# A change to a kernel

A Trainium2 kernel in raw Bass. Each change is traced through the code before it is run; then its result is given, and at the end why.

## The inputs

The reference program's inputs, by name, type and shape:

~~~text
x: float32 [16, 256, 512]
ctx_512: float32 [16, 256, 256]
fside_BxSxS_0: float32 [16, 256, 256]
L0_xattn_a_ln1_g: float32 [512]
L0_xattn_a_ln1_b: float32 [512]
L0_xattn_a_ln2_g: float32 [256]
L0_xattn_a_ln2_b: float32 [256]
L0_xattn_a_Wq: float32 [512, 512]
L0_xattn_a_bq: float32 [512]
L0_xattn_a_Wk: float32 [256, 512]
L0_xattn_a_bk: float32 [512]
L0_xattn_a_Wv: float32 [256, 512]
L0_xattn_a_bv: float32 [512]
L0_xattn_a_Wo: float32 [512, 512]
L0_xattn_a_bo: float32 [512]
L0_xattn_v_ln1_g: float32 [512]
L0_xattn_v_ln1_b: float32 [512]
L0_xattn_v_ln2_g: float32 [256]
L0_xattn_v_ln2_b: float32 [256]
L0_xattn_v_Wq: float32 [512, 512]
L0_xattn_v_bq: float32 [512]
L0_xattn_v_Wk: float32 [256, 512]
L0_xattn_v_bk: float32 [512]
L0_xattn_v_Wv: float32 [256, 512]
L0_xattn_v_bv: float32 [512]
L0_xattn_v_Wo: float32 [512, 512]
L0_xattn_v_bo: float32 [512]
L0_xattn_ln_g: float32 [512]
L0_xattn_ln_b: float32 [512]
L0_xattn_fc_W: float32 [512, 512]
L0_xattn_fc_b: float32 [512]
~~~

## The kernel

This version passes the check below. Parts that the changes do not touch are left out, as marked.

~~~python
from contextlib import ExitStack
import concourse.bass as bass
from concourse import mybir
F32 = mybir.dt.float32
F32R = mybir.dt.float32r
ALU = mybir.AluOpType
ACT = mybir.ActivationFunctionType
AX_X = mybir.AxisListType.X
P = 128
EPS = 1e-5
MODS = ("a", "v")
VECTORS = [((m, n), f"L0_xattn_{MODS[m]}_{n}") for m in (0, 1) for n in ("ln1_g", "ln2_g", "ln2_b", "bq", "bk", "bv")]
VECTORS += [(n, f"L0_xattn_{n}") for n in ("ln_g", "ln_b")]
def build(nc, a):
    B, S, D = a["x"].shape
    D2 = a["ctx_512"].shape[2]
    E = a["L0_xattn_a_Wq"].shape[1]
    DC, EC, D2C = D // P, E // P, D2 // P
    T = S // P
    TILES = 2 * T
    PAIRS = B // 2
    ROWS = TILES * P
    SCALE = float(E) ** -0.5
# ... lines 24 to 28 left out
    def par(m, name):
        return a[f"L0_xattn_{MODS[m]}_{name}"]
    ctx = ExitStack()
    with ctx:
        def sb(name, shape, dt=F32, stack=ctx):
            return stack.enter_context(nc.sbuf_tensor(name, shape, dt))
        def sem(name):
            return ctx.enter_context(nc.semaphore(name))
        prod = [ctx.enter_context(nc.psum_tensor(f"prod{k}", [P, 512], F32)) for k in range(4)]
        turn = [ctx.enter_context(nc.psum_tensor(f"turn{k}", [P, 512], F32)) for k in range(4)]
# ... lines 39 to 50 left out
        u_col = sb("u_col", [P, 2, D2C])
        w_row = sb("w_row", [P, 2, D])
        r0 = sb("r0", [P, TILES, 2])
        r0_scratch = sb("r0_scratch", [P, 2, D2C + EC])
        one_128th = sb("one_128th", [P, 1])
        minus_half = sb("minus_half", [P, TILES])
# ... lines 57 to 77 left out
        x_res = sb("x_res", [P, TILES, D])
        z1 = sb("z1", [P, TILES, D])
        z2 = sb("z2", [P, 2, TILES, D2])
        probs = sb("probs", [P, 2, 2, T, S])
        y = sb("y", [P, TILES, D])
        yn = sb("yn", [P, 2, D])
        first = ExitStack()
        WqT = [sb(f"WqT{m}", [P, EC, D], stack=first) for m in (0, 1)]
        w_diag = sb("w_diag", [P, 2, DC, P], stack=first)
        vec_rows = sb("vec_rows", [64, P], stack=first)
        w_scratch = sb("w_scratch", [P, D2 + 1], stack=first)
        norm_rows = sb("norm_rows", [P, 2, 2 * D + 2 * D2 + 1], stack=first)
        M_scaled = sb("M_scaled", [P, 2, DC, D2], stack=first)
        WkT = [sb(f"WkT{m}", [P, EC, D2 + 1], stack=first) for m in (0, 1)]
        first.close()
        z2r_hi = sb("z2r_hi", [P, 2, TILES, D2], F32R)
        z2r_lo = sb("z2r_lo", [P, 2, TILES, D2], F32R)
        z1T_hi = sb("z1T_hi", [P, DC, ROWS], F32R)
        z1T_lo = sb("z1T_lo", [P, DC, ROWS], F32R)
        z2T_hi = sb("z2T_hi", [P, 2, D2C, ROWS], F32R)
        z2T_lo = sb("z2T_lo", [P, 2, D2C, ROWS], F32R)
        tT_hi = sb("tT_hi", [P, 2, D2C, ROWS], F32R)
        tT_lo = sb("tT_lo", [P, 2, D2C, ROWS], F32R)
        second = ExitStack()
        bo_v = sb("bo_v", [P, D], stack=second)
        b2_rows = sb("b2_rows", [P, 2, D2], stack=second)
        scratch = sb("scratch", [P, D2], stack=second)
        fcW_b = sb("fcW_b", [P, DC, D], stack=second)
        Wo = [sb(f"Wo{m}", [P, EC, D], stack=second) for m in (0, 1)]
        second.close()
        WvT = [x_res[:, 2 * m:2 * m + 2, :].rearrange("p n d -> p (n d)").rearrange("p (c e) -> p c e", c=EC)
               for m in (0, 1)]
        fcW = y
        WA_scaled_sb = yn
        WqT_b1 = probs[:].rearrange("p b m t s -> p (b m t s)").rearrange("p (c e) -> p c e", c=EC)
        cT_hi = sb("cT_hi", [P, 2, 2, D2C, S], F32R)
        cT_lo = sb("cT_lo", [P, 2, 2, D2C, S], F32R)
        share_hi = sb("share_hi", [P, 4, 512], F32R)
        share_lo = sb("share_lo", [P, 4, 512], F32R)
        vec_at, NVEC = {}, 0
        for key, name in VECTORS:
            vec_at[key] = (NVEC, a[name].shape[0] // P)
            NVEC += vec_at[key][1]
        def vec_cols(key):
            at, c = vec_at[key]
            return vec[:, at:at + c]
        def col(kind, m, k0=0, k1=4):
            at = (kind * 2 + m) * 4
            return cols[:, at + k0:at + k1]
        r0_cols = cols[:, 32:34]
        u_b2 = cols[:, 34:36]
        G1S, BQ, W, BV = range(4)
        b1_row, g1_row = [[norm_rows[:, m, k * D:(k + 1) * D] for m in (0, 1)] for k in (0, 1)]
        g2_row = [norm_rows[:, m, 2 * D:2 * D + D2] for m in (0, 1)]
        b2_one_row = [norm_rows[:, m, 2 * D + D2:2 * D + 2 * D2 + 1] for m in (0, 1)]
        ld = {k: sem(k + "_loaded") for k in ("vec", "WqT1", "WkT0", "WkT1", "WvT0", "WvT1", "Wo0", "Wo1", "b2_rows", "fc_b",
                                              "fcW", "norm_rows0", "norm_rows1", "rows")}
        ld["WqT0"] = [sem("WqT0_left_loaded"), sem("WqT0_right_loaded")]
# ... lines 136 to 141 left out
        g1s_ready = sem("g1s_ready")
        products = sem("products")
        sums = sem("sums")
        bq_cols = sem("bq_cols")
        w_dots = sem("w_dots")
        diag_ready = sem("diag_ready")
        r0_parts = sem("r0_parts")
        r0_full = sem("r0_full")
        r0_ready = sem("r0_ready")
# ... lines 151 to 156 left out
        M_full = sem("M_full")
# ... lines 158 to 161 left out
        u_full = sem("u_full")
        u_ready = sem("u_ready")
# ... lines 164 to 188 left out
        zc_full, zc_hi, zc_lo = sem("zc_full"), sem("zc_hi"), sem("zc_lo")
# ... lines 190 to 214 left out
        def wait(eng, s, pair, per, n):
            v = pair * per + n
            if not isinstance(v, int) or v > 0:
                eng.wait_ge(s, v)
        def passes(hi_l, lo_l, hi_r, lo_r):
            return ((hi_l, hi_r), (hi_l, lo_r), (lo_l, hi_r))
        def steps(program):
            def run(eng):
                program(-1, False, True, True)
                program(0, True, True, True)
                with eng.Fori(1, PAIRS - 2) as i:
                    program(i, True, True, True)
                program(PAIRS - 2, True, True, False)
                program(PAIRS - 1, True, False, False)
            return run
        block = ctx.enter_context(nc.Block())
        @block.sync
        def _(sp):
            def load_x(p):
                for b in (0, 1):
                    sp.dma_start(x_in[:, b * T:(b + 1) * T, :].rearrange("p t d -> p (t d)"),
                                 x_rows[p, :, b, :]).then_inc(x_loaded, 16)
            def load_ctx(p, m):
                sp.dma_start(z2[:, m, :, :].rearrange("p (b t) d -> p b (t d)", b=2),
                             ctx_rows[m][p, :, :, :]).then_inc(ctx_loaded[m], 16)
            def load_res(p):
                for b in (0, 1):
                    sp.dma_start(x_res[:, b * T:(b + 1) * T, :].rearrange("p t d -> p (t d)"),
                                 x_rows[p, :, b, :]).then_inc(res_loaded, 16)
            def weight(dst, src, s):
                sp.dma_start(dst[:], src.rearrange("(c p) n -> p c n", p=P)).then_inc(s, 16)
            def row(dst, src, s):
                sp.dma_start(dst, src[None, :].to_broadcast([P, src.shape[0]])).then_inc(s, 16)
            sp.dma_start(vec_rows[0:NVEC, :], a["vectors"]).then_inc(ld["vec"], 16)
            weight(WkT[0], a["WkT0"], ld["WkT0"])
# ... lines 250 to 272 left out
            def body(i, back, front, norms):
                X, Y, Z = i, i + 1, i + 2
# ... lines 275 to 308 left out
        def _(pe):
            def mm(out, l, r, start, stop):
                return nc.tensor.matmul(out, l, r, start=start, stop=stop)
# ... lines 312 to 314 left out
            for m in (0, 1):
                pe.wait_ge(ld[f"WkT{m}"], 16)
                for j in range(DC):
                    k = m * DC + j
                    if j % 2 == 0 and j // 2 < len(ld[f"WqT{m}"]):
                        pe.wait_ge(ld[f"WqT{m}"][j // 2], 16)
                    if k >= 4:
                        pe.wait_ge(M_scaled_done, k - 3)
                        pe.wait_ge(w_dots, k - 3)
                    for e in range(EC):
                        last = mm(prod[k % 4][:, 0:D2 + 1], WqT[m][:, e, j * P:(j + 1) * P], WkT[m][:, e, :],
                                  e == 0, e == EC - 1)
                    last.then_inc(M_full, 1)
            pe.wait_ge(vec_ready, 1)
            pe.wait_ge(ones_ready, 1)
            def key_term(m):
                pe.wait_ge(M_scaled_done, DC + 3 + m)
                pe.wait_ge(w_dots, DC + 3 + m)
                pe.wait_ge(bq_cols, m + 1)
                for j in range(D2C):
                    for e in range(EC):
                        last = mm(prod[2 + m][:, j:j + 1], WkT[m][:, e, j * P:(j + 1) * P], col(BQ, m, e, e + 1),
                                  e == 0, e == EC - 1)
                last.then_inc(u_full, 1)
            for m in (0, 1):
                pe.wait_ge(diag_ready, m + 1)
# ... lines 341 to 343 left out
                if m == 0:
                    key_term(0)
            def row_terms():
                pe.wait_ge(r0_parts, 6)
                mm(prod[3][:, D2C:D2C + 2], ones[:], r0_cols, True, True).then_inc(r0_full, 1)
            def output_weights():
                for m in (0, 1):
                    pe.wait_ge(ld[f"WvT{m}"], 16)
                    pe.wait_ge(ld[f"Wo{m}"], 16)
                    for j in range(D2C):
                        k = m * D2C + j
                        wait(pe, zc_lo, 0, 4, k + 1)
                        for e in range(EC):
                            last = mm(turn[k][:], WvT[m][:, e, j * P:(j + 1) * P], Wo[m][:, e, :], e == 0, e == EC - 1)
                        last.then_inc(WA_full, 1)
            def constant_rows():
                wait(pe, exp_done, 0, 8, 2)
                pe.wait_ge(row_sums, 2 * EC)
                mm(prod[0][:], ones[:], c_row[:], True, True).then_inc(rows_full, 1)
                wait(pe, exp_done, 0, 8, 4)
                pe.wait_ge(f_parts, 2)
                mm(prod[1][:], ones[:], f_row[:], True, False)
                mm(prod[1][:], ones[:], fcW_b[:, 0, :], False, False)
                mm(prod[1][:], ones[:], fcW_b[:, 1, :], False, True).then_inc(rows_full, 1)
            def body(i, back, front, norms):
                X, Y = i, i + 1
                def turn_z1(k):
                    if k == 0 and back:
                        wait(pe, z1_ready, Y, 4, 4)
                    if not back and k >= 2:
                        pe.wait_ge(w_ready, k - 1)
                    wait(pe, pt_lo, X, 4, k + 1)
                    for n in range(TILES):
                        if k == 0 and not back:
                            pe.wait_ge(z1_ready, n + 1)
                        last = nc.tensor.transpose(turn[k][:, n * P:(n + 1) * P], z1[:, n, k * P:(k + 1) * P], ident[:])
                    last.then_inc(zx_full, 1)
                def context(k):
                    b, m = divmod(k, 2)
                    wait(pe, pt_lo, X, 4, k + 1)
                    wait(pe, out_ready, X - 1, 4, k + 1)
                    if isinstance(i, int) and i == 0 and k < 2:
                        pe.wait_ge(rows_ready, k + 1)
                    if b == 0:
                        wait(pe, z2r_lo_done, X, 2, m + 1)
                    for j in range(D2C):
                        for kt in range(T):
                            l = (z2r_hi[:, m, b * T + kt, j * P:(j + 1) * P], z2r_lo[:, m, b * T + kt, j * P:(j + 1) * P])
                            r = (share_hi[:, k, kt * S:(kt + 1) * S], share_lo[:, k, kt * S:(kt + 1) * S])
                            for q, (ll, rr) in enumerate(passes(*l, *r)):
                                last = mm(prod[k][:, j * S:(j + 1) * S], ll, rr, kt == 0 and q == 0,
                                          kt == T - 1 and q == 2)
                    last.then_inc(c_full, 1)
                def project(k):
                    m, j = divmod(k, D2C)
                    if back:
                        wait(pe, c_lo, X, 4, k + 1)
                    elif k < 2:
                        pe.wait_ge(M_lo_done[0], DC)
                    else:
                        pe.wait_ge(M_lo_done[1], DC)
                        pe.wait_ge(u_ready, 2)
                        pe.wait_ge(r0_ready, 1)
                    for c in range(DC):
                        if k == 0:
                            wait(pe, zx_lo, Y, 4, c + 1)
                        l = (M_hi[:, m, c, j * P:(j + 1) * P], M_lo[:, m, c, j * P:(j + 1) * P])
                        for q, (ll, rr) in enumerate(passes(*l, z1T_hi[:, c, :], z1T_lo[:, c, :])):
                            last = mm(prod[k][:], ll, rr, c == 0 and q == 0, c == DC - 1 and q == 2)
                    last.then_inc(t_full, 1)
                def turn_z2(k):
                    m, j = divmod(k, D2C)
                    wait(pe, z2_ready, Y, 8, 4 * m + 4)
                    wait(pe, zx_lo, Y, 4, k + 1)
                    for n in range(TILES):
                        last = nc.tensor.transpose(turn[k][:, n * P:(n + 1) * P], z2[:, m, n, j * P:(j + 1) * P], ident[:])
                    last.then_inc(zc_full, 1)
                def output(n):
# ... lines 422 to 428 left out
                    for m in (0, 1):
                        for j in range(D2C):
                            l = (cT_hi[:, b, m, j, t * P:(t + 1) * P], cT_lo[:, b, m, j, t * P:(t + 1) * P])
                            for q, (ll, rr) in enumerate(passes(*l, WA_hi[:, m, j, :], WA_lo[:, m, j, :])):
                                last = mm(prod[n][:], ll, rr, (m, j, q) == (0, 0, 0), (m, j, q) == (1, D2C - 1, 2))
                    last.then_inc(f_full, 1)
                def scores(k):
# ... lines 436 to 450 left out
                def turn_y(n):
                    wait(pe, yn_ready, X, 4, n + 1)
                    if front:
                        wait(pe, zc_lo, Y, 4, n + 1)
                    for c in range(DC):
                        last = nc.tensor.transpose(turn[n][:, c * P:(c + 1) * P], yn[:, n % 2, c * P:(c + 1) * P], ident[:])
                    last.then_inc(yt_full, 1)
                def linear(n):
                    wait(pe, yt_lo, X, 4, n + 1)
                    if front:
                        wait(pe, exp_done, Y, 8, 2 * n + 2)
                    for c in range(DC):
                        l = (share_hi[:, n, c * P:(c + 1) * P], share_lo[:, n, c * P:(c + 1) * P])
                        for q, (ll, rr) in enumerate(passes(*l, fc_hi[:, c, :], fc_lo[:, c, :])):
                            last = mm(prod[n][:], ll, rr, c == 0 and q == 0, c == DC - 1 and q == 2)
                    last.then_inc(h_full, 1)
                def turn_probs(k):
# ... lines 468 to 471 left out
                    else:
                        pe.wait_ge(WA_scaled, k + 1)
                        pe.wait_ge(row_sums, 2 * EC)
                    for kt in range(T):
                        for t in range(T):
                            last = nc.tensor.transpose(turn[k][:, kt * S + t * P:kt * S + (t + 1) * P],
                                                       probs[:, b, m, t, kt * P:(kt + 1) * P], ident[:])
                    last.then_inc(pt_full, 1)
                for k in range(4):
                    if front:
                        turn_z1(k)
                    if back:
                        context(k)
                if not back:
                    key_term(1)
                if front:
                    for k in range(4):
                        project(k)
                        turn_z2(k)
                        if not back and k == 0:
                            row_terms()
                for n in range(4):
                    if back:
                        output(n)
                        if n >= 2:
                            turn_y(n - 2)
                if not front:
                    linear(0)
                for k in range(4):
                    if front:
                        scores(k)
                    if back and k in (1, 2):
                        turn_y(k + 1)
                if not back:
                    output_weights()
                for n in range(4):
# ... lines 508 to 514 left out
                if front:
                    turn_probs(3)
                if not back:
                    constant_rows()
            steps(body)(pe)
        @block.scalar
        def _(act):
            def hi(out, in_, **kw):
                return nc.scalar.activation(out, in_, ACT.Identity if "bias" in kw else ACT.Copy, **kw)
            def hi_M(m, j):
                act.wait_ge(M_scaled_done, m * DC + j + 1)
                hi(M_hi[:, m, j, :], M_scaled[:, m, j, :]).then_inc(M_hi_done, 1)
            def sum_products(m):
                act.wait_ge(products, m + 1)
                for e in range(EC):
                    nc.scalar.activation(WqT_b1[:, e, :], WqT_b1[:, e, :], ACT.Copy,
                                         accum_out=col(BQ, m, e, e + 1)).then_inc(sums, 1)
            def diagonals(m):
                for j in range(DC):
                    act.wait_ge(w_dots, m * DC + j + 1)
                    last = hi(w_diag[:, m, j, :], ident[:], scale=col(W, m, j, j + 1))
                last.then_inc(diag_ready, 1)
            act.wait_ge(ident_ready, 1)
            hi_M(0, 0)
            hi_M(0, 1)
            sum_products(0)
            hi_M(0, 2)
            hi_M(0, 3)
            diagonals(0)
            for j in range(DC):
                hi_M(1, j)
            diagonals(1)
            sum_products(1)
            def hi_fc():
                act.wait_ge(ld["fcW"], 16)
                for c in range(DC):
                    hi(fc_hi[:, c, :], fcW[:, c, :], scale=vec_cols("ln_g")[:, c:c + 1]).then_inc(fc_hi_done, 1)
            def hi_WA():
                for m in (0, 1):
                    for j in range(D2C):
                        k = m * D2C + j
                        act.wait_ge(WA_full, k + 1)
                        if k >= 2:
                            act.wait_ge(WA_lo_done, k - 1)
                        hi(WA_scaled_sb[:, k % 2, :], turn[k][:],
                           scale=vec_cols((m, "ln2_g"))[:, j:j + 1]).then_inc(WA_scaled, 1)
                        act.wait_ge(WA_scaled, k + 1)
                        hi(WA_hi[:, m, j, :], WA_scaled_sb[:, k % 2, :]).then_inc(WA_hi_done, 1)
            def rows_c_f():
                for k, row in enumerate((c_row, f_row)):
                    act.wait_ge(rows_full, k + 1)
                    nc.scalar.activation(row[:], prod[k][:], ACT.Copy).then_inc(rows_ready, 1)
            def body(i, back, front, norms):
                X, Y = i, i + 1
                def sum_product(k):
                    n, m = divmod(k, 2)
                    slot = probs[:, k % 4 // 2, k % 2, :, :].rearrange("p t s -> p (t s)")
                    wait(act, r_product, Y, 8, k + 1)
                    nc.scalar.activation(slot, slot, ACT.Copy, accum_out=r_sum[:, n, m:m + 1]).then_inc(r_summed, 1)
                def hi_y(n):
                    wait(act, yt_full, X, 4, n + 1)
                    hi(share_hi[:, n, :], turn[n][:]).then_inc(yt_hi, 1)
                def exp(k):
                    b, m = divmod(k, 2)
                    wait(act, bias_ready, Y, 4, k + 1)
                    for t in range(T):
                        nc.scalar.activation(probs[:, b, m, t, :], prod[k][:, t * S:(t + 1) * S], ACT.Exp,
                                             bias=exp_bias[:, b, m, t:t + 1],
                                             accum_out=exp_sum[:, b, m, t:t + 1]).then_inc(exp_done, 1)
                def normalise(k):
                    b, m = divmod(k, 2)
                    wait(act, inv_ready, Y, 4, k + 1)
                    for t in range(T):
                        nc.scalar.activation(probs[:, b, m, t, :], probs[:, b, m, t, :], ACT.Copy,
                                             scale=exp_inv[:, b, m, t:t + 1]).then_inc(probs_ready, 1)
                for k in range(4):
                    if front:
                        wait(act, zx_full, Y, 4, k + 1)
                        hi(z1T_hi[:, k, :], turn[k][:]).then_inc(zx_hi, 1)
                    if back:
                        b, m = divmod(k, 2)
                        wait(act, c_full, X, 4, k + 1)
                        hi(cT_hi[:, b, m, :, :].rearrange("p j s -> p (j s)"), prod[k][:]).then_inc(c_hi, 1)
                    if back and front and k >= 2:
                        sum_product(2 * k - 4)
                        sum_product(2 * k - 3)
                if not back:
                    for k in range(4):
                        sum_product(k)
                if front:
                    for k in range(4):
                        m, j = divmod(k, D2C)
                        if j == 0:
                            wait(act, z2_ready, Y, 8, 4 * m + 4)
                            hi(z2r_hi[:, m, :, :].rearrange("p n d -> p (n d)"),
                               z2[:, m, :, :].rearrange("p n d -> p (n d)")).then_inc(z2r_hi_done, 1)
                        wait(act, t_full, Y, 4, k + 1)
                        hi(tT_hi[:, m, j, :], prod[k][:], bias=u_col[:, m, j:j + 1]).then_inc(t_hi, 1)
                        wait(act, zc_full, Y, 4, k + 1)
                        hi(z2T_hi[:, m, j, :], turn[k][:]).then_inc(zc_hi, 1)
                        sum_product(k + 4)
                if back:
                    for n in range(3):
                        hi_y(n)
                if not back:
                    hi_fc()
                if front:
# ... lines 622 to 624 left out
                if front:
# ... lines 626 to 631 left out
                    normalise(3)
                    if not back:
                        hi_WA()
                    for k in range(4):
# ... lines 636 to 641 left out
        def _(dve):
            def lo(out, in_, h):
                return nc.vector.tensor_tensor(out, in_, h.bitcast(F32), ALU.subtract)
            def lo_scaled(out, in_, s, h):
                return nc.vector.scalar_tensor_tensor(out, in_, s, h.bitcast(F32), ALU.mult, ALU.subtract)
            def x_bn_stats(p):
                wait(dve, x_loaded, p, 32, 32)
                for n in range(TILES):
                    nc.vector.bn_stats(x_bn[:, n, :], x_in[:, n, :]).then_inc(x_bn_done, 1)
            def x_bn_wait(p):
                wait(dve, x_bn_done, p, 4, 4)
            def x_bn_aggr():
                for n in range(TILES):
                    nc.vector.bn_aggr(x_mv[:, n, :], x_bn[:, n, :]).then_inc(x_stats, 1)
            def norm_x(p, n):
                wait(dve, x_rstd_done, p, 1, 1)
                nc.vector.tensor_scalar(z1[:, n, :], x_in[:, n, :], x_mv[:, n, 0:1], x_rstd[:, n:n + 1],
                                        ALU.subtract, ALU.mult).then_inc(z1_ready, 1)
            def ctx_bn_stats(p, m):
                wait(dve, ctx_loaded[m], p, 16, 16)
                for n in range(TILES):
                    nc.vector.bn_stats(ctx_bn[:, m, n, :], z2[:, m, n, :]).then_inc(ctx_bn_done, 1)
            def ctx_bn_wait(p, m):
                wait(dve, ctx_bn_done, p, 8, 4 * m + 4)
            def ctx_bn_aggr(m):
                for n in range(TILES):
                    nc.vector.bn_aggr(ctx_mv[:, m, n, :], ctx_bn[:, m, n, :]).then_inc(ctx_stats, 1)
            def norm_ctx(p, m):
                wait(dve, ctx_rstd_done, p, 2, m + 1)
                for n in range(TILES):
                    nc.vector.tensor_scalar(z2[:, m, n, :], z2[:, m, n, :], ctx_mv[:, m, n, 0:1],
                                            ctx_rstd[:, m, n:n + 1], ALU.subtract, ALU.mult).then_inc(z2_ready, 1)
            nc.vector.memset(ones[:], 1.0).then_inc(ones_ready, 1)
            dve.wait_ge(vec_turned, 1)
            nc.vector.tensor_copy(vec[:, 0:NVEC], turn[3][:, 0:NVEC]).then_inc(vec_ready, 1)
            dve.wait_ge(vec_ready, 1)
            for m in (0, 1):
                nc.vector.tensor_scalar(col(G1S, m), vec_cols((m, "ln1_g")), SCALE, None, ALU.mult).then_inc(g1s_ready, 1)
            dve.wait_ge(g1s_ready, 2)
            def lo_M(j):
                dve.wait_ge(M_hi_done, DC + j + 1)
                lo(M_lo[:, 1, j, :], M_scaled[:, 1, j, :], M_hi[:, 1, j, :]).then_inc(M_lo_done[1], 1)
            for k in range(2 * DC):
                m, j = divmod(k, DC)
                dve.wait_ge(ld[f"norm_rows{m}"], 16)
                dve.wait_ge(M_full, k + 1)
                nc.vector.scalar_tensor_tensor(M_scaled[:, m, j, :], prod[k % 4][:, 0:D2], col(G1S, m, j, j + 1),
                                               g2_row[m], ALU.mult, ALU.mult).then_inc(M_scaled_done, 1)
                if k > 0:
                    dve.wait_ge(w_dots, k)
                nc.vector.tensor_tensor_reduce(w_scratch[:], prod[k % 4][:, 0:D2 + 1], b2_one_row[m], 1.0, 0.0, ALU.mult,
                                               ALU.add, col(W, m, j, j + 1)).then_inc(w_dots, 1)
                if k == 3:
                    x_bn_stats(0)
                    x_bn_wait(0)
                    x_bn_aggr()
            def w_rows(m):
                dve.wait_ge(w_full, m + 1)
                nc.vector.scalar_tensor_tensor(w_row[:, m, :], turn[2 + m][:], SCALE, g1_row[m], ALU.mult,
                                               ALU.mult).then_inc(w_ready, 1)
            w_rows(0)
            for n in range(TILES):
                norm_x(0, n)
            w_rows(1)
            ctx_bn_stats(0, 0)
            ctx_bn_wait(0, 0)
            ctx_bn_aggr(0)
            dve.wait_ge(w_ready, 2)
            def key_terms():
                for m in (0, 1):
                    dve.wait_ge(u_full, m + 1)
                    nc.vector.scalar_tensor_tensor(u_col[:, m, :], prod[2 + m][:, 0:D2C], SCALE, vec_cols((m, "ln2_g")),
                                                   ALU.mult, ALU.mult).then_inc(u_ready, 1)
                    nc.vector.tensor_tensor_reduce(r0_scratch[:, m, 0:D2C], prod[2 + m][:, 0:D2C], vec_cols((m, "ln2_b")),
                                                   1.0, 0.0, ALU.mult, ALU.add, u_b2[:, m:m + 1]).then_inc(r0_parts, 1)
                    nc.vector.tensor_tensor_reduce(r0_scratch[:, m, D2C:D2C + EC], col(BQ, m), vec_cols((m, "bk")),
                                                   1.0, 0.0, ALU.mult, ALU.add, r0_cols[:, m:m + 1]).then_inc(r0_parts, 1)
                dve.wait_ge(r0_parts, 4)
                nc.vector.tensor_tensor(r0_cols, r0_cols, u_b2, ALU.add).then_inc(r0_parts, 2)
            def row_terms():
                dve.wait_ge(r0_full, 1)
                for n in range(TILES):
                    last = nc.vector.tensor_scalar(r0[:, n, :], prod[3][:, D2C:D2C + 2], SCALE, None, ALU.mult)
                last.then_inc(r0_ready, 1)
            def value_bias(k):
                m, half = divmod(k, 2)
                if k == 0:
                    dve.wait_ge(ld["b2_rows"], 32)
                if half == 0:
                    dve.wait_ge(ld[f"WvT{m}"], 16)
                for e in (2 * half, 2 * half + 1):
                    if m + e:
                        dve.wait_ge(dots, m * EC + e)
                    nc.vector.tensor_tensor_reduce(scratch[:], WvT[m][:, e, :], b2_rows[:, m, :], 1.0, 0.0, ALU.mult,
                                                   ALU.add, col(BV, m, e, e + 1)).then_inc(dots, 1)
                if half:
                    dve.wait_ge(dots, (m + 1) * EC)
                    nc.vector.tensor_tensor(col(BV, m), col(BV, m), vec_cols((m, "bv")), ALU.add).then_inc(bv_ready, 1)
            def output_row(k):
                m, half = divmod(k, 2)
                if half == 0:
                    dve.wait_ge(ld[f"Wo{m}"], 16)
                    dve.wait_ge(bv_ready, m + 1)
                for e in (2 * half, 2 * half + 1):
                    if m + e == 0:
                        dve.wait_ge(rows_begun, 3)
                    else:
                        dve.wait_ge(row_sums, m * EC + e)
                    nc.vector.scalar_tensor_tensor(c_row[:], Wo[m][:, e, :], col(BV, m, e, e + 1), c_row[:], ALU.mult,
                                                   ALU.add).then_inc(row_sums, 1)
            def lo_fc(c):
                dve.wait_ge(fc_hi_done, c + 1)
                lo_scaled(fc_lo[:, c, :], fcW[:, c, :], vec_cols("ln_g")[:, c:c + 1], fc_hi[:, c, :]).then_inc(fc_lo_done, 1)
            def body(i, back, front, norms):
                X, Y, Z = i, i + 1, i + 2
                for k in range(4):
                    if front:
                        wait(dve, zx_hi, Y, 4, k + 1)
                        lo(z1T_lo[:, k, :], turn[k][:], z1T_hi[:, k, :]).then_inc(zx_lo, 1)
                    if back:
                        b, m = divmod(k, 2)
                        wait(dve, c_hi, X, 4, k + 1)
                        lo(cT_lo[:, b, m, :, :].rearrange("p j s -> p (j s)"), prod[k][:],
                           cT_hi[:, b, m, :, :].rearrange("p j s -> p (j s)")).then_inc(c_lo, 1)
                if not back:
                    key_terms()
                    norm_ctx(0, 0)
                    ctx_bn_stats(0, 1)
                    ctx_bn_wait(0, 1)
                    ctx_bn_aggr(1)
                    for j in range(DC):
                        lo_M(j)
                    dve.wait_ge(M_lo_done[1], DC)
                    row_terms()
                    norm_ctx(0, 1)
                if norms and back:
                    x_bn_stats(Z)
                if front:
                    for k in range(4):
                        m, j = divmod(k, D2C)
                        wait(dve, t_hi, Y, 4, k + 1)
                        if norms and back and k == 0:
                            x_bn_wait(Z)
                        nc.vector.scalar_tensor_tensor(tT_lo[:, m, j, :], prod[k][:], u_col[:, m, j:j + 1],
                                                       tT_hi[:, m, j, :].bitcast(F32), ALU.add,
                                                       ALU.subtract).then_inc(t_lo, 1)
                        if norms and back and k == 0:
                            x_bn_aggr()
                        wait(dve, zc_hi, Y, 4, k + 1)
                        lo(z2T_lo[:, m, j, :], turn[k][:], z2T_hi[:, m, j, :]).then_inc(zc_lo, 1)
                        if isinstance(i, int) and i == 0:
                            lo_fc(k)
                if isinstance(i, int) and i == 0:
                    dve.wait_ge(fc_lo_done, DC)
                def norm_x_tiles(n0, n1):
                    wait(dve, r_product, Y, 8, 8)
                    for n in range(n0, n1):
                        norm_x(Z, n)
                if norms and back:
                    norm_x_tiles(0, TILES - 2)
                def norm_y(n):
                    wait(dve, y_rstd_done, X, 4, n + 1)
                    if n >= 2:
                        wait(dve, yt_full, X, 4, n - 1)
                    nc.vector.tensor_scalar(yn[:, n % 2, :], y[:, n, :], y_mv[:, n, 0:1], y_rstd[:, n:n + 1],
                                            ALU.subtract, ALU.mult).then_inc(yn_ready, 1)
                def lo_y(n):
                    wait(dve, yt_hi, X, 4, n + 1)
                    lo(share_lo[:, n, :], turn[n][:], share_hi[:, n, :]).then_inc(yt_lo, 1)
                def invert(k):
                    b, m = divmod(k, 2)
                    wait(dve, exp_done, Y, 8, 2 * k + 2)
                    nc.vector.reciprocal(exp_inv[:, b, m, :], exp_sum[:, b, m, :]).then_inc(inv_ready, 1)
                def row_max(k):
                    b, m = divmod(k, 2)
                    wait(dve, s_full, Y, 4, k + 1)
                    nc.vector.tensor_reduce(neg_max[:, b, m, :], prod[k][:].rearrange("p (t s) -> p t s", t=T),
                                            AX_X, ALU.max, negate=True).then_inc(max_ready, 1)
                if back:
                    for n in range(4):
                        wait(dve, f_full, X, 4, n + 1)
                        wait(dve, res_ready, X, 4, n + 1)
                        wait(dve, stored[n // T], X - 1, 16, 16)
                        nc.vector.tensor_tensor(y[:, n, :], prod[n][:], x_res[:, n, :], ALU.add).then_inc(y_ready, 1)
                        if n > 0:
                            norm_y(n - 1)
# ... lines 828 to 872 left out
                for n in range(4):
# ... lines 874 to 878 left out
                    if back:
                        wait(dve, h_full, X, 4, n + 1)
                        wait(dve, yf_ready, X, 4, n + 1)
                        nc.vector.tensor_tensor(y[:, n, :], prod[n][:], y[:, n, :], ALU.add).then_inc(out_ready, 1)
                    if norms:
                        if n >= 2:
# ... lines 885 to 893 left out
            steps(body)(dve)
        @block.gpsimd
        def _(pool):
            nc.gpsimd.memset(ident[:], 0.0).then_inc(zeroed, 1)
            pool.wait_ge(zeroed, 1)
            nc.gpsimd.affine_select(out=ident[:], in_=ident[:], compare_op=ALU.not_equal, fill=1.0, base=0,
                                    pattern=[[-1, P]], channel_multiplier=1).then_inc(ident_ready, 1)
            nc.gpsimd.memset(minus_half[:], -0.5).then_inc(zeroed, 1)
            nc.gpsimd.memset(eps[:], EPS).then_inc(zeroed, 1)
            nc.gpsimd.memset(one_128th[:], 1.0 / P).then_inc(zeroed, 1)
            pool.wait_ge(zeroed, 4)
            def rstd(ve, out, mv, width, stats, stats_at, ve_done, ve_at, done):
                wait(pool, stats, *stats_at)
                nc.gpsimd.tensor_tensor(ve, mv, eps[:, 0:width], ALU.add).then_inc(ve_done, 1)
                wait(pool, ve_done, *ve_at)
                nc.gpsimd.tensor_tensor(out, ve, minus_half[:, 0:width], ALU.pow).then_inc(done, 1)
            def rstd_x(p):
                rstd(x_ve[:], x_rstd[:], x_mv[:, :, 1], TILES, x_stats, (p, 4, 4), x_ve_done, (p, 1, 1), x_rstd_done)
            def rstd_ctx(p, m):
                rstd(ctx_ve[:, m, :], ctx_rstd[:, m, :], ctx_mv[:, m, :, 1], TILES, ctx_stats, (p, 8, 4 * m + 4),
                     ctx_ve_done, (p, 2, m + 1), ctx_rstd_done)
            def product(m):
                pool.wait_ge(ld[f"norm_rows{m}"], 16)
                for loaded in ld[f"WqT{m}"]:
                    pool.wait_ge(loaded, 16)
                if m:
                    pool.wait_ge(sums, EC)
                nc.gpsimd.tensor_tensor(WqT_b1, WqT[m][:], b1_row[m][:, None, :].to_broadcast([P, EC, D]),
                                        ALU.mult).then_inc(products, 1)
            def bq_column(m):
                pool.wait_ge(sums, (m + 1) * EC)
                nc.gpsimd.tensor_tensor(col(BQ, m), col(BQ, m), vec_cols((m, "bq")), ALU.add).then_inc(bq_cols, 1)
            def lo_M(j):
                pool.wait_ge(M_hi_done, j + 1)
                nc.gpsimd.tensor_tensor(M_lo[:, 0, j, :], M_scaled[:, 0, j, :], M_hi[:, 0, j, :].bitcast(F32),
                                        ALU.subtract).then_inc(M_lo_done[0], 1)
            pool.wait_ge(vec_ready, 1)
            product(0)
            for j in range(DC):
                lo_M(j)
            bq_column(0)
            rstd_x(0)
            product(1)
            bq_column(1)
            pool.wait_ge(w_ready, 2)
            def linear_row_products():
                pool.wait_ge(ld["fcW"], 16)
                nc.gpsimd.tensor_tensor(fcW_b[:], fcW[:], vec_cols("ln_b")[:, :, None].to_broadcast([P, DC, D]),
                                        ALU.mult).then_inc(f_parts, 1)
            def linear_row_sum():
                pool.wait_ge(f_parts, 1)
                nc.gpsimd.tensor_tensor(fcW_b[:, 0:2, :], fcW_b[:, 0:2, :], fcW_b[:, 2:4, :], ALU.add).then_inc(f_parts, 1)
            def lo_WA(k):
                m, j = divmod(k, D2C)
                pool.wait_ge(WA_hi_done, k + 1)
                nc.gpsimd.tensor_tensor(WA_lo[:, m, j, :], WA_scaled_sb[:, k % 2, :], WA_hi[:, m, j, :].bitcast(F32),
                                        ALU.subtract).then_inc(WA_lo_done, 1)
            def body(i, back, front, norms):
                X, Y, Z = i, i + 1, i + 2
                if front:
                    wait(pool, z1_ready, Y, 4, 4)
                    for k in range(2 * TILES):
                        n, m = divmod(k, 2)
                        if k < 4:
                            wait(pool, pt_full, X, 4, k + 1)
                        else:
                            wait(pool, r_summed, Y, 8, k - 3)
                        nc.gpsimd.tensor_tensor(probs[:, k % 4 // 2, k % 2, :, :].rearrange("p t s -> p (t s)"),
                                                z1[:, n, :], w_row[:, m, :], ALU.mult).then_inc(r_product, 1)
                        if not back and k in (1, 3):
                            rstd_ctx(0, k // 2)
                if back:
                    wait(pool, res_loaded, X, 32, 32)
                    if isinstance(i, int) and i == 0:
                        pool.wait_ge(rows_ready, 1)
                    for n in range(TILES):
                        nc.gpsimd.tensor_tensor(x_res[:, n, :], x_res[:, n, :], c_row[:], ALU.add).then_inc(res_ready, 1)
                if norms and back:
                    rstd_x(Z)
                if not back:
                    pool.wait_ge(ld["fc_b"], 16)
                    pool.wait_ge(ld["rows"], 32)
                    nc.gpsimd.tensor_tensor(c_row[:], c_row[:], bo_v[:], ALU.add).then_inc(rows_begun, 1)
                    nc.gpsimd.tensor_tensor(f_row[:], f_row[:], one_128th[:].to_broadcast([P, D]),
                                            ALU.mult).then_inc(rows_begun, 1)
                    pool.wait_ge(rows_begun, 2)
                    nc.gpsimd.tensor_tensor(c_row[:], c_row[:], one_128th[:].to_broadcast([P, D]),
                                            ALU.mult).then_inc(rows_begun, 1)
                def lo_z2_rows():
                    for m in (0, 1):
                        wait(pool, z2r_hi_done, Y, 2, m + 1)
                        nc.gpsimd.tensor_tensor(z2r_lo[:, m, :, :].rearrange("p n d -> p (n d)"),
                                                z2[:, m, :, :].rearrange("p n d -> p (n d)"),
                                                z2r_hi[:, m, :, :].rearrange("p n d -> p (n d)").bitcast(F32),
                                                ALU.subtract).then_inc(z2r_lo_done, 1)
# ... lines 989 to 994 left out
                if front:
                    wait(pool, r_summed, Y, 8, 8)
                    if not back:
                        pool.wait_ge(r0_ready, 1)
                    nc.gpsimd.tensor_tensor(r_sb[:], r_sum[:], r0[:], ALU.add).then_inc(r_ready, 1)
                    wait(pool, r_ready, Y, 1, 1)
                    for k in range(4):
                        b, m = divmod(k, 2)
                        wait(pool, max_ready, Y, 4, k + 1)
                        r = r_sb[:, b * T:(b + 1) * T, m]
                        nc.gpsimd.tensor_tensor(neg_top[:, b, m, :], neg_max[:, b, m, :], r, ALU.subtract).then_inc(top_ready, 1)
                        wait(pool, top_ready, Y, 4, k + 1)
                        nc.gpsimd.tensor_tensor(exp_bias[:, b, m, :], neg_top[:, b, m, :], r, ALU.add).then_inc(bias_ready, 1)
                if back:
                    if isinstance(i, int) and i == 0:
                        pool.wait_ge(rows_ready, 2)
                    for n in range(TILES):
                        wait(pool, yn_ready, X, 4, n + 1)
                        nc.gpsimd.tensor_tensor(y[:, n, :], y[:, n, :], f_row[:], ALU.add).then_inc(yf_ready, 1)
                if not back:
                    lo_z2_rows()
# ... lines 1016 to 1026 left out
def kernel(**inputs):
# ... lines 1028 to 1042 left out
    for name, value in laid.items():
        v = _np.ascontiguousarray(value)
        arrays[f"in_{name}_dram"] = v
        aps[name] = nc.dram_tensor(f"in_{name}_dram", v.shape, _mybir.dt.from_np(v.dtype), kind="ExternalInput").ap()
    aps["out"] = nc.dram_tensor("out_0_dram", inputs["x"].shape, _mybir.dt.float32, kind="ExternalOutput").ap()
# ... lines 1048 to 1051 left out
~~~

## The check

Each version is built for the chip and then run in the instruction-level simulator with its race detector on. The run must end, and the outputs must be finite and agree with the reference within bounds. A version can fail by a data race, a semaphore race, a deadlock, NaN or inf, wrong values, a read of memory that it has not written, or a refusal by the build. The simulator fills memory that was never written with NaN and refuses most reads of bytes that still belong to an earlier tile. The race detector takes semaphore waits and drains, with what follows from them, as order. Queue order serves between TensorE's matmuls and transposes, except in the row-tile case below; on another engine it does not order a compute instruction's write after an earlier compute instruction's read, whatever the distance. It also counts as data races, when nothing orders them, two engines on one PSUM bank and 32-partition quadrant, reads included; two matmuls from different row tiles of one tiling mode into one bank and quadrant; and two Pool instructions in which different Q7 cores both read or both write the same 16 partitions, the cores being counted from each operand's start partition. A wait on an engine's compute instruction covers its earlier compute instructions. Most reads of SBUF or PSUM bytes last written under another tensor's name are refused, padding included.

## Change 1, to the kernel above

~~~diff
--- before.py
+++ after.py
@@ -87,8 +87,9 @@
         vec_rows = sb("vec_rows", [64, P], stack=first)
         w_scratch = sb("w_scratch", [P, D2 + 1], stack=first)
         norm_rows = sb("norm_rows", [P, 2, 2 * D + 2 * D2 + 1], stack=first)
+        WkT = {1: sb("WkT1", [P, EC, D2 + 1], stack=first)}
         M_scaled = sb("M_scaled", [P, 2, DC, D2], stack=first)
-        WkT = [sb(f"WkT{m}", [P, EC, D2 + 1], stack=first) for m in (0, 1)]
+        WkT[0] = sb("WkT0", [P, EC, D2 + 1], stack=first)
         first.close()
         z2r_hi = sb("z2r_hi", [P, 2, TILES, D2], F32R)
         z2r_lo = sb("z2r_lo", [P, 2, TILES, D2], F32R)
@@ -109,7 +110,7 @@
                for m in (0, 1)]
         fcW = y
         WA_scaled_sb = yn
-        WqT_b1 = probs[:].rearrange("p b m t s -> p (b m t s)").rearrange("p (c e) -> p c e", c=EC)
+        WqT_b1 = [probs[:].rearrange("p b m t s -> p (b m t s)").rearrange("p (c e) -> p c e", c=EC), WqT[1]]
         cT_hi = sb("cT_hi", [P, 2, 2, D2C, S], F32R)
         cT_lo = sb("cT_lo", [P, 2, 2, D2C, S], F32R)
         share_hi = sb("share_hi", [P, 4, 512], F32R)
@@ -402,8 +403,9 @@
                         pe.wait_ge(M_lo_done[0], DC)
                     else:
                         pe.wait_ge(M_lo_done[1], DC)
-                        pe.wait_ge(u_ready, 2)
-                        pe.wait_ge(r0_ready, 1)
+                        pe.wait_ge(u_ready, k - 1)
+                        if k == 3:
+                            pe.wait_ge(r0_ready, 1)
                     for c in range(DC):
                         if k == 0:
                             wait(pe, zx_lo, Y, 4, c + 1)
@@ -482,13 +484,13 @@
                         turn_z1(k)
                     if back:
                         context(k)
-                if not back:
-                    key_term(1)
                 if front:
                     for k in range(4):
                         project(k)
                         turn_z2(k)
                         if not back and k == 0:
+                            key_term(1)
+                        if not back and k == 1:
                             row_terms()
                 for n in range(4):
                     if back:
@@ -527,7 +529,7 @@
             def sum_products(m):
                 act.wait_ge(products, m + 1)
                 for e in range(EC):
-                    nc.scalar.activation(WqT_b1[:, e, :], WqT_b1[:, e, :], ACT.Copy,
+                    nc.scalar.activation(WqT_b1[m][:, e, :], WqT_b1[m][:, e, :], ACT.Copy,
                                          accum_out=col(BQ, m, e, e + 1)).then_inc(sums, 1)
             def diagonals(m):
                 for j in range(DC):
@@ -544,7 +546,6 @@
             for j in range(DC):
                 hi_M(1, j)
             diagonals(1)
-            sum_products(1)
             def hi_fc():
                 act.wait_ge(ld["fcW"], 16)
                 for c in range(DC):
@@ -599,6 +600,7 @@
                         sum_product(2 * k - 4)
                         sum_product(2 * k - 3)
                 if not back:
+                    sum_products(1)
                     for k in range(4):
                         sum_product(k)
                 if front:
@@ -707,15 +709,16 @@
             ctx_bn_wait(0, 0)
             ctx_bn_aggr(0)
             dve.wait_ge(w_ready, 2)
-            def key_terms():
-                for m in (0, 1):
-                    dve.wait_ge(u_full, m + 1)
-                    nc.vector.scalar_tensor_tensor(u_col[:, m, :], prod[2 + m][:, 0:D2C], SCALE, vec_cols((m, "ln2_g")),
-                                                   ALU.mult, ALU.mult).then_inc(u_ready, 1)
-                    nc.vector.tensor_tensor_reduce(r0_scratch[:, m, 0:D2C], prod[2 + m][:, 0:D2C], vec_cols((m, "ln2_b")),
-                                                   1.0, 0.0, ALU.mult, ALU.add, u_b2[:, m:m + 1]).then_inc(r0_parts, 1)
-                    nc.vector.tensor_tensor_reduce(r0_scratch[:, m, D2C:D2C + EC], col(BQ, m), vec_cols((m, "bk")),
-                                                   1.0, 0.0, ALU.mult, ALU.add, r0_cols[:, m:m + 1]).then_inc(r0_parts, 1)
+            dve.wait_ge(products, 2)
+            def key_term(m):
+                dve.wait_ge(u_full, m + 1)
+                nc.vector.scalar_tensor_tensor(u_col[:, m, :], prod[2 + m][:, 0:D2C], SCALE, vec_cols((m, "ln2_g")),
+                                               ALU.mult, ALU.mult).then_inc(u_ready, 1)
+                nc.vector.tensor_tensor_reduce(r0_scratch[:, m, 0:D2C], prod[2 + m][:, 0:D2C], vec_cols((m, "ln2_b")),
+                                               1.0, 0.0, ALU.mult, ALU.add, u_b2[:, m:m + 1]).then_inc(r0_parts, 1)
+                nc.vector.tensor_tensor_reduce(r0_scratch[:, m, D2C:D2C + EC], col(BQ, m), vec_cols((m, "bk")),
+                                               1.0, 0.0, ALU.mult, ALU.add, r0_cols[:, m:m + 1]).then_inc(r0_parts, 1)
+            def row_parts():
                 dve.wait_ge(r0_parts, 4)
                 nc.vector.tensor_tensor(r0_cols, r0_cols, u_b2, ALU.add).then_inc(r0_parts, 2)
             def row_terms():
@@ -764,7 +767,7 @@
                         lo(cT_lo[:, b, m, :, :].rearrange("p j s -> p (j s)"), prod[k][:],
                            cT_hi[:, b, m, :, :].rearrange("p j s -> p (j s)")).then_inc(c_lo, 1)
                 if not back:
-                    key_terms()
+                    key_term(0)
                     norm_ctx(0, 0)
                     ctx_bn_stats(0, 1)
                     ctx_bn_wait(0, 1)
@@ -772,8 +775,9 @@
                     for j in range(DC):
                         lo_M(j)
                     dve.wait_ge(M_lo_done[1], DC)
-                    row_terms()
                     norm_ctx(0, 1)
+                    key_term(1)
+                    row_parts()
                 if norms and back:
                     x_bn_stats(Z)
                 if front:
@@ -791,6 +795,8 @@
                         lo(z2T_lo[:, m, j, :], turn[k][:], z2T_hi[:, m, j, :]).then_inc(zc_lo, 1)
                         if isinstance(i, int) and i == 0:
                             lo_fc(k)
+                        if not back and k == 1:
+                            row_terms()
                 if isinstance(i, int) and i == 0:
                     dve.wait_ge(fc_lo_done, DC)
                 def norm_x_tiles(n0, n1):
@@ -917,8 +923,8 @@
                 for loaded in ld[f"WqT{m}"]:
                     pool.wait_ge(loaded, 16)
                 if m:
-                    pool.wait_ge(sums, EC)
-                nc.gpsimd.tensor_tensor(WqT_b1, WqT[m][:], b1_row[m][:, None, :].to_broadcast([P, EC, D]),
+                    pool.wait_ge(M_full, 2 * DC)
+                nc.gpsimd.tensor_tensor(WqT_b1[m][:], WqT[m][:], b1_row[m][:, None, :].to_broadcast([P, EC, D]),
                                         ALU.mult).then_inc(products, 1)
             def bq_column(m):
                 pool.wait_ge(sums, (m + 1) * EC)
@@ -934,7 +940,6 @@
             bq_column(0)
             rstd_x(0)
             product(1)
-            bq_column(1)
             pool.wait_ge(w_ready, 2)
             def linear_row_products():
                 pool.wait_ge(ld["fcW"], 16)
@@ -962,6 +967,8 @@
                                                 z1[:, n, :], w_row[:, m, :], ALU.mult).then_inc(r_product, 1)
                         if not back and k in (1, 3):
                             rstd_ctx(0, k // 2)
+                        if not back and k == 1:
+                            bq_column(1)
                 if back:
                     wait(pool, res_loaded, X, 32, 32)
                     if isinstance(i, int) and i == 0:
~~~

### Trace

1. The diff, hunk by hunk.
- `WkT1` is allocated before `M_scaled`, `WkT0` after it. Bytes of the `first` region move.
- `WqT_b1` becomes a list: `probs` view for m=0, `WqT[1]` itself for m=1.
- `project(2)` waits `u_ready` 1, `project(3)` waits `u_ready` 2 and `r0_ready`.
- PE: `key_term(1)` moves from before `project(0)` to after `turn_z2(0)`; `row_terms()` from after k=0 to after k=1. Banks `prod[3]`.
- ACT: `sum_products(1)` moves into the first body, after the four z1T copies.
- DVE: added `wait_ge(products, 2)`; `key_terms` is split into `key_term(m)` and `row_parts`; the calls move, `row_terms` to after k=1 of the t loop.
- Pool: `product(1)` waits `M_full` 8 instead of `sums` 4 and writes `WqT[1]`; `bq_column(1)` moves after r product k=1.

2. Shapes. `w_row[:, m, :]` takes `turn[2 + m][:]`, so D=512 and DC=4. A `probs` slot of T*S takes `z1[:, n, :]`, so T*S=512, S=256, T=2, TILES=4, ROWS=512. `cT_hi ... "p j s -> p (j s)"` takes `prod[k][:]`, so D2C=2 and D2=256. The 2048-element view of `probs` is EC x 512, so EC=4.

3. Addresses relative to the start of `first`, bytes per partition.
`WqT0` 0-8192, `WqT1` 8192-16384, `w_diag` 16384-20480, `vec_rows` 20480-20992, `w_scratch` 20992-22020 (257*4=1028), `norm_rows` 22020-34316 (2*1537*4=12296).
Before: `M_scaled` 34316-42508, `WkT0` 42508-46620, `WkT1` 46620-50732.
After: `WkT1` 34316-38428, `M_scaled` 38428-46620, `WkT0` 46620-50732. The total is unchanged.
After `first.close()` the same bytes are handed out in 8192-byte tensors: `z2r_hi` 0, `z2r_lo` 8192, `z1T_hi` 16384, `z1T_lo` 24576, `z2T_hi` 32768, `z2T_lo` 40960, `tT_hi` 49152, `tT_lo` 57344.
So old `WkT1` lay under `z2T_lo` and `tT_hi`; new `WkT1` lies under `z2T_hi`.
Slices of `z2T_hi` are 2048 bytes: [0,0] 32768-34816, [0,1] 34816-36864, [1,0] 36864-38912, [1,1] 38912-40960.

4. Question: does `key_term(1)` finish reading `WkT1` before `z2T_hi` is written?
The reader is `mm(prod[2 + m][:, j:j + 1], WkT[m][:, e, j * P:(j + 1) * P], ...)`. With m=1, e=0, j=0 it reads bytes 34316-34828. That meets `z2T_hi[0,0]` in 34316-34816, 500 bytes. Rounding starts to 32 bytes moves `WkT1` to about 34344, still inside.
PE in body(-1): `project(0)`, `turn_z2(0)` (whose last transpose gives `zc_full` 1), then `key_term(1)`.
ACT for k=0: `wait(act, t_full, Y, 4, k + 1)`, `hi(tT_hi...)`, `wait(act, zc_full, Y, 4, k + 1)` with Y=0, so `zc_full` >= 1, then `hi(z2T_hi[:, m, j, :], turn[k][:])` into 32768-34816.
`zc_full` 1 is raised by an instruction ahead of `key_term(1)` on PE, so it covers nothing of `key_term(1)`.

5. Could another wait order that ACT write after the read? The completion signal of `key_term(1)` is `u_full` 2, awaited only by DVE `key_term(1)`, which raises `u_ready` 2 and `r0_parts`. Before its k=0 write, ACT waits `zx_full` 4, `products` 2, `r_product` 4, `z2_ready` 4, `t_full` 1, `zc_full` 1. The `z2_ready` 4 comes from `norm_ctx(0, 0)`, ahead of DVE `key_term(1)`. `r_product` 1 to 4 are Pool's and Pool waits for `bq_cols` inputs only, not `u_full`. None follows `u_full` 2. The write and the read stand unordered: a write-after-read race on SBUF between ACT and PE.
The opposite direction is equally open: `key_term(1)` waits `M_scaled_done`, `w_dots` and `bq_cols` 2, none of which follows the z2T write.

6. The later slices. `z2T_hi[0,1]` is written after `zc_full` 2, from `turn_z2(1)`, which PE issues after `key_term(1)`; matmuls complete in program order on TensorE, so that one is ordered. [1,0] likewise. Only the head of `WkT1` is exposed.

7. `WkT0` under `tT_hi` (49152-50732) and `z2T_lo`: `key_term(0)` precedes `project(0)` on PE, so `t_full` 1 covers it. Closed.

8. `M_scaled` at 38428-46620. M=0 part ends 42524 and is read by Pool `lo_M`; `project(0)` waits `M_lo_done[0]` 4, before any z2T write. M=1 part is read by DVE `lo_M`, with `dve.wait_ge(M_lo_done[1], DC)` before DVE writes `z2T_lo`. Closed.

9. `product(1)` reads `b1_row[1]`, 28168-30216, under `z1T_lo[1]` and `[2]`. DVE's new `dve.wait_ge(products, 2)` precedes them. Its in-place write of `WqT1` waits `M_full` 8, so PE reads are done. `z2r_lo` (8192-16384) is written by Pool after `bq_column(1)`, which waits `sums` 8. Ordered.

10. Does the chain hang? Pool k=1: `rstd_ctx(0, 0)`, then `bq_column(1)` waits `sums` 8. ACT reaches `sum_products(1)` after `zx_full` 4, needing z1 and `w_ready` only. PE `project(0)` needs `M_lo_done[0]` and `zx_lo`; `turn_z2(0)` needs `z2_ready` 4; `key_term(1)` needs `bq_cols` 2. DVE `key_term(1)` needs `u_full` 2, after `norm_ctx(0, 1)`, whose Pool rstd at k=3 needs no `r_summed`. DVE `row_terms` after k=1 needs `r0_full`, raised by PE after `turn_z2(1)`. No cycle.

11. `project(2)` waiting only `u_ready` 1: DVE reads `prod[2]` again after that increment, and ACT needs `u_col[:, 1]`. PE passed `row_terms` with `r0_parts` 6 just before, which covers both. `project(3)` waits `r0_ready`, so `prod[3]` is free.

12. The fault is in step 5 and is independent of schedule for the detector: no chain of waits links the two accesses. A wrong value or a refused read would need ACT's write to land before PE's first matmul; ACT must first run `hi(tT_hi...)`, so the read probably comes first in time and the detector should report the unordered pair. Forecast: a data race on the bytes shared by `WkT1` and `z2T_hi[0,0]`.

Verdict before the run: it fails with a data race (chance of passing: 6 in 100).

### Result

The version failed with a data race.

~~~text
RaceCondition: Single-core race (core 0)
WRITE(z2T_hi) without proper synchronization with prior op READ(WkT1) which is PE instruction #82, but this WRITE is only synchronized with PE instructions through #81.
Prior Instruction I-321 :  PE Matmult wait:S[bq_cols]>=2 out=[dt.float32@prod3_set:[[512, 128], [1, 1]]] in=[dt.float32@cols_set+12:[[36, 128], [1, 1]], dt.float32@WkT1_set:[[1028, 128], [1, 128]]] start_tensor_calc=True stop_tensor_calc=False tile_size=(128, 128) tile_position=(0, 0) 
Current Instruction I-1925 : ACT Activation wait:S[zc_full]>=1 out=[dt.float32r@z2T_hi_set:[[2048, 128], [1, 512]]] in=[dt.float32@turn0_set:[[512, 128], [1, 512]], 0, 1, 0] func=ActivationFunctionType.Copy  update:S[zc_hi]++1
~~~

## Trying a fix

Step 5 found this. The prior READ, PE #82, is the first `key_term(1)` matmul (`bq_cols` >= 2, `WkT1`); #81 ends `turn_z2(0)`, which is all that the current WRITE's `zc_full` >= 1 covers. ACT lacks `u_full` 2 before `z2T_hi[0,0]`.

~~~diff
--- before.py
+++ after.py
@@ -614,4 +614,6 @@
                         hi(tT_hi[:, m, j, :], prod[k][:], bias=u_col[:, m, j:j + 1]).then_inc(t_hi, 1)
                         wait(act, zc_full, Y, 4, k + 1)
+                        if not back and k == 0:
+                            act.wait_ge(u_full, 2)
                         hi(z2T_hi[:, m, j, :], turn[k][:]).then_inc(zc_hi, 1)
                         sum_product(k + 4)
~~~

`u_full` 2 comes from the last matmul of `key_term(1)`, so every read of `WkT1` precedes the write. The new risk is a deadlock, but `key_term(1)` needs `bq_cols` 2, hence `sums` 8, which ACT has already raised, and nothing that follows this write. The later slices already wait for PE work behind `key_term(1)`. A hidden fault in a left-out line is the remaining doubt. Chance of passing: 87 in 100.

The patched version passed the check.

The run confirms the forecast: the race is gone and no deadlock or hidden fault followed; the patched version was not run on a chip. The patch cures the fault and keeps every line of the change. It gives up the overlap of ACT's first `z2T_hi` copy with `key_term(1)`. The wait covers slightly more than the shared bytes need, because only the term's last matmul raises `u_full`. The other slices need no such line.

## Why change 1 failed

The rule is the check's: a write on another engine needs an order from semaphore waits or drains after an earlier read of its bytes. A wait for a compute instruction's increment covers the instruction that raises it, the compute instructions ahead of it on that engine, and what those had waited for, but nothing issued behind it. Before the change `key_term(1)` preceded `project(0)`, so `t_full` covered its reads.

On a chip the hazard is real: the Trainium skill's architecture page says engines synchronize only through semaphores. ACT reaches the shared bytes late in its slice, so a corrupted product needs a slow PE; that timing is not run.

The trace in hindsight. The forecast was right, and steps 4 and 5 decided it.

Step 5 is false in one phrase: "Pool waits for `bq_cols` inputs only". Before `r_product` 4 Pool's body also waits `z1_ready` 4, then `ctx_stats` and `ctx_ve_done` through `rstd_ctx(0, 0)`; none of these follows `u_full` 2, so the finding holds.

Step 4's 32-byte rounding was a guess, and its figure is wrong: 34344 is not a multiple of 32, and rounding each start up from 20992 gives 34368, which is still inside the slice. Step 12's guess that the read comes first agrees with the message, which has the read as the prior instruction.

Steps 6 to 11 named no second fault, and the patched version keeps the reordered waits they cleared.

To carry over. When a read is moved later on its queue or its buffer is re-addressed, recompute which later tensor reuses those bytes and check that some chain of waits or drains orders its write after the read.
